# A change to a kernel

A Trainium2 kernel in raw Bass. Each change is traced through the code before it is run; then its result is given, and at the end why.

## The inputs

From the reference program:

~~~python
kernel_name = 'mk_adj_resnorm_d4_adj_r2_ca4e2f'
~~~

The reference program's inputs, by name, type and shape:

~~~text
x: float32 [1354, 256]
adj: float32 [1354, 1354]
L0_gnn_weight: float32 [256, 256]
L1_gnn_W_sa: float32 [256, 256]
L1_gnn_a_sa: float32 [1, 512]
L1_gnn_W_gcnb: float32 [256, 256]
L1_gnn_b_gcnb: float32 [256]
L1_gnn_Wa: float32 [1, 512]
L1_gnn_ba: float32 [1]
L1_gnn_Wb: float32 [1, 512]
L1_gnn_bb: float32 [1]
L2_gnn_W: float32 [256, 256]
L2_gnn_b: float32 [256]
L3_gnn_W_stack: float32 [2, 256, 512]
~~~

## The kernel

This version passes the check below. Parts that the changes do not touch are left out, as marked.

~~~python
from contextlib import ExitStack
import concourse.bass as bass
from concourse import mybir
F32 = mybir.dt.float32
BF16 = mybir.dt.bfloat16
F32R = mybir.dt.float32r
ALU = mybir.AluOpType
ACT = mybir.ActivationFunctionType
AX = mybir.AxisListType
P = 128
BANK = 512
LN_EPS = 1e-5
ATTN_EPS = 1e-5
SLOPE = 0.01
# ... lines 15 to 17 left out
        self.sem = sem
class Own:
    def __init__(self, eng, sem):
        self.eng, self.sem, self.n = eng, sem, 0
# ... lines 22 to 25 left out
    def link(self, ins):
        self.eng.wait_ge(self.sem, self.mark(ins))
def gnn_stack(nc, x, adj, w0, w_sa, a_sa, w_gcn, b_gcn, wa, ba, wb, bb, w2, b2, w3, out):
    N, D = x.shape
    T = -(-N // P)
    FULL = N // P
    TAIL = N - FULL * P
    NP = T * P
    KD = D // P
    assert D == 2 * P and T - FULL == 1 and w3.shape[0] == 2
    CH = [(c, min(c + BANK, N)) for c in range(0, N, BANK)]
    NC = len(CH)
    EB = BANK // P
    BANKS_T = -(-T // EB)
    RING = 4
# ... lines 41 to 51 stand in the diff
        return g * EB, min(g * EB + EB, T)
    ctx = ExitStack()
    with ctx:
# ... lines 55 to 57 left out
        def sem(name):
            return Count(ctx.enter_context(nc.semaphore(name)))
        adjT = sb("adjT", [P, T, NP])
        x_all = sb("x_all", [P, T, D])
        xs = sb("xs", [P, 2, D])
        vbuf = sb("vbuf", [P, 4, D])
        ident = sb("ident", [P, P])
        identb = sb("identb", [P, P], BF16)
        ones = sb("ones", [P, P])
# ... lines 67 to 76 left out
        es = early("es", 8 * BANK, [P, 2, BANK])
        W2 = sb("W2", [P, KD, D])
        W2_base = nc.sbuf_base - KD * D * 4
        W3 = sb("W3", [P, 2, KD, 2 * D])
# ... lines 81 to 102 left out
        rden = sb("rden", [P, G, EB])
# ... lines 104 to 107 left out
        LONG = NP * 4
        SLOT = T * D * 4
        FEAT = -(-T * 2 * (D + 2) * 4 // 32) * 32
        at_e, at_z = 0, FEAT
        at_h, at_x, at_p = at_z + SLOT, at_z + 2 * SLOT, at_z + 3 * SLOT
        at_n = at_p + SLOT
        at_s = at_n + LONG
        at_m = at_s + LONG
# ... lines 116 to 120 left out
        def at(name, offset, shape, dt=F32):
            return nc.alloc_sbuf_tensor_at(name, shape, dt, offset=base + offset)
# ... lines 123 to 141 left out
        cT = at("cT", at_h, [P, KD, NP])
        xb = at("xb", at_x, [P, T, D])
        xp5 = at("xp5", at_p, [P, T, D])
        nslb = at("nslb", at_n, [P, NP])
        esumb = at("esumb", at_s, [P, NP])
        mask_at = [at_m + b * LONG for b in range(3)] + [at_n, at_g, at_s]
        maskT = [at(f"maskT{b}", o, [P, NP], F32R) for b, o in enumerate(mask_at)]
        signs = at("signs", at_g, [P, 2, NP], BF16)
        M3 = at("M3", at_w, [P, 2, KD, D])
        W3T = at("W3T", at_e + 3 * LONG + 8 * D, [P, 2, KD, D])
# ... lines 152 to 161 stand in the diff
        def bankb(b):
            return psum[:, b, :].bitcast(BF16)
        adj_in = [sem("adj_in_0"), sem("adj_in_1"), sem("adj_in_2")]
# ... lines 165 to 178 left out
        class Norm:
            def __init__(s, n):
                s.var_ready, s.rstd_ready, s.x_ready = sem(n + "_var_ready"), sem(n + "_rstd_ready"), sem(n + "_x_ready")
        NA, NB, NM = Norm("binary"), Norm("attn"), Norm("mean")
# ... lines 183 to 196 left out
        class Ready:
            xT_ready, proj_ready = sem("mean_xT_ready"), sem("mean_proj_ready")
        C = Ready
        q_done, qT_ready, s_done, st_ready, rm_step = sem("q_done"), sem("qT_ready"), sem("s_done"), sem("st_ready"), sem("rm_step")
        max_turned, negmax_ready, dgm_ready, max_ready = (
# ... lines 202 to 207 stand in the diff
        NG = Norm("gat")
        block = ctx.enter_context(nc.Block())
        def chunk(g):
# ... lines 211 to 217 stand in the diff
        def tiles_to(g):
            return sum(len(tiles(n)) for n in range(g))
        @block.sync
        def _(sp):
# ... lines 222 to 226 left out
            for g in range(BANKS_T):
                t0, t1 = grp(g)
                t1 = min(t1, FULL)
                sp.dma_start(x_all[:, t0:t1, :], x[t0 * P:t1 * P, :].rearrange("(t p) d -> p t d", p=P)).then_inc(x_in[g].sem, 16)
            sp.wait_ge(pads_zero.sem, 1)
            sp.dma_start(x_all[0:64, FULL, :], x[FULL * P:FULL * P + 64, :]).then_inc(x_in[BANKS_T - 1].sem, 16)
            sp.dma_start(x_all[64:TAIL, FULL, :], x[FULL * P + 64:N, :]).then_inc(x_in[BANKS_T - 1].sem, 16)
# ... lines 234 to 238 left out
            sp.dma_start(adj_rows[64:TAIL, b, 0:N], adj[FULL * P + 64:N, :]).then_inc(adj_in_tail.sem, 16)
            sp.dma_start(W2[:, :, :], w2.rearrange("(k p) n -> p k n", p=P)).then_inc(late_in.sem, 16)
            for l in range(2):
                sp.dma_start(W3[:, l, :, :], w3[l].rearrange("(k p) n -> p k n", p=P)).then_inc(late_in.sem, 16)
# ... lines 243 to 259 left out
        def _(pool):
            nc.gpsimd.memset(ident[:, :], 0.0).then_inc(pool_chain.sem, 1)
# ... lines 262 to 281 left out
            def rsqrt(nm, i):
                r = kk(i)
                pool.wait_ge(nm.var_ready.sem, i + 1)
                nc.gpsimd.tensor_tensor(rstd[0:r, i % 4, :], veps[0:r, i % 4, :], nhalf[0:r, :], ALU.pow)\
                    .then_inc(nm.rstd_ready.sem, 1)
            for i in range(T):
                rsqrt(NA, i)
            for i in range(T):
                r = kk(i)
                pool.wait_ge(NA.x_ready.sem, T)
                nc.gpsimd.tensor_scalar(xp5[0:r, i, :], x_all[0:r, i, :], 0.5, 1.0, ALU.add, ALU.mult).then_inc(xp5_ready.sem, 1)
# ... lines 293 to 306 left out
            def add_bias2(i):
                r = kk(i)
                pool.wait_ge(b2_scaled.sem, i + 1)
                nc.gpsimd.tensor_tensor(bias2[0:r, i, :], bias2[0:r, i, :], x_all[0:r, i, :], ALU.add).then_inc(xb2_ready.sem, 1)
# ... lines 311 to 316 left out
            def add_probs(g, j):
# ... lines 318 to 320 left out
                if j == 0:
                    if g >= 2:
                        pool.wait_ge(gat_den.sem, g - 1)
                    nc.gpsimd.tensor_copy(e, buf(g)[:, 0, 0:w]).then_inc(es_added.sem, 1)
                else:
                    pool.wait_ge(es_added.sem, g * T + j)
                    nc.gpsimd.tensor_tensor(es[0:r, g % 2, 0:w], es[0:r, g % 2, 0:w], buf(g)[0:r, j, 0:w], ALU.add)\
                        .then_inc(es_added.sem, 1)
            for g in range(G - 2):
                for j in range(T):
# ... lines 331 to 345 stand in the diff
            own = Own(act, act_own.sem)
            act.dma_start(w0n[:, :, :], w0.rearrange("(k p) d -> p k d", p=P)).then_inc(w0_in.sem, 16)
            def adj_evac(i):
                if i >= PARTS:
                    act.wait_ge(agga_done.sem, i - PARTS + 1)
                for g in range(BANKS_T):
                    k0, k1 = grp(g)
                    act.wait_ge(adjT_turned.sem, i * BANKS_T + g + 1)
                    src = bank((i % 2) * BANKS_T + g, 0, (k1 - k0) * P).rearrange("p (k n) -> p k n", n=P)
                    nc.scalar.activation(adjT[:, k0:k1, i * P:(i + 1) * P], src, ACT.Copy)
                    nc.scalar.activation(hi[:, i % PARTS, k0:k1, :], src, ACT.Copy).then_inc(adjT_banks_read.sem, 1)
# ... lines 357 to 360 left out
            nc.scalar.activation(w0T[:, :, :], bankb(7)[:, 0:KD * D].rearrange("p (k n) -> p k n", k=KD),
                                 ACT.Copy).then_inc(w0T_ready.sem, 1)
            for g in range(BANKS_T):
                t0, t1 = grp(g)
                act.wait_ge(pos_ps.sem, g + 1)
                nc.scalar.activation(posT[:, :, t0 * P:t1 * P],
                                     bankb(3 + g).rearrange("p (k n) -> p k n", k=KD)[:, :, 0:(t1 - t0) * P],
                                     ACT.Copy).then_inc(posT_ready.sem, 1)
            for i in range(1, T):
                adj_evac(i)
            def degree(n, rows, src, dst):
                act.wait_ge(act_own.sem, own.mark(nc.scalar.activation(signs[0:rows, n % 2, 0:N], src, ACT.Sign)))
# ... lines 373 to 421 left out
            def w3T_evac(l):
                if l == 1:
                    act.wait_ge(m3_ps.sem, 1)
                for half in range(2):
                    act.wait_ge(w3_turned.sem, 2 * l + half + 1)
                    nc.scalar.activation(W3T[:, half, :, :], bank(half).rearrange("p (k n) -> p k n", k=KD),
                                         ACT.Copy).then_inc(w3T_ready.sem, 1)
            def m3_evac(l):
                act.wait_ge(m3_ps.sem, l + 1)
                nc.scalar.activation(M3[:, l, :, :], bank(2).rearrange("p (k n) -> p k n", k=KD),
                                     ACT.Copy).then_inc(m3_ready.sem, 1)
            def gate(i):
                r = kk(i)
                act.wait_ge(gate_in.sem, i + 1)
                nc.scalar.activation(vbuf[0:r, i % 4, :], vbuf[0:r, i % 4, :], ACT.Tanh, scale=0.5).then_inc(gate_ready.sem, 1)
            def high_half(i):
                r = kk(i)
                act.wait_ge(NB.x_ready.sem, i + 1)
                nc.scalar.activation(xhl[0:r, i, 0, :], x_all[0:r, i, :], ACT.Copy).then_inc(xh_ready.sem, 1)
            def scale_b2(i):
# ... lines 442 to 445 left out
                nc.scalar.activation(bias2[0:r, i, :], b2b[0:r, :], ACT.Copy, scale=brow[0:r, i:i + 1]).then_inc(b2_scaled.sem, 1)
# ... lines 447 to 457 left out
            for c, (c0, c1) in enumerate(CH):
                for m in range(KD):
                    act.wait_ge(c_done.sem, c * KD + m + 1)
                    nc.scalar.activation(cT[:, m, c0:c1], bank(c * KD + m, 0, c1 - c0), ACT.Copy).then_inc(cT_ready.sem, 1)
            def xT_evac(i):
                r = kk(i)
                act.wait_ge(c_turned.sem, i + 1)
                nc.scalar.activation(xT[0][:, :, i * P:i * P + r], bank(2 + i % 2, 0, KD * P)
                                     .rearrange("p (k n) -> p k n", k=KD)[:, :, 0:r], ACT.Copy).then_inc(C.xT_ready.sem, 1)
            def wh_evac(i):
                r = kk(i)
                act.wait_ge(wh_done.sem, i + 1)
                nc.scalar.activation(Wh[0][0:r, i, :], psum[0:r, 5, 0:D], ACT.Copy).then_inc(C.proj_ready.sem, 1)
            def q_evac(g):
# ... lines 472 to 484 stand in the diff
                if g >= 1:
                    act.wait_ge(max_ready.sem, g)
                for n, i in enumerate(tiles(g)):
                    r = kk(i)
                    nc.scalar.activation(dg[0:r, n, :], ident[0:r, :], ACT.Copy, scale=negmax[0:r, n:n + 1]).then_inc(dgm_ready.sem, 1)
            def exp_probs(g, j):
                r, w = kk(j), chunk(g)[2]
                act.wait_ge(sub_done.sem, g * T + j + 1)
                nc.scalar.activation(buf(g)[0:r, j, 0:w], buf(g)[0:r, j, 0:w], ACT.Exp).then_inc(prob_ready.sem, 1)
# ... lines 494 to 500 stand in the diff
                    act.wait_ge(rden_spread.sem, g)
                for n, i in enumerate(tiles(g)):
                    r = kk(i)
                    nc.scalar.activation(dgd[0:r, n, :], ident[0:r, :], ACT.Copy, scale=rden[0:r, g, n:n + 1]).then_inc(dgd_ready.sem, 1)
            def rdb_evac(g):
                w = chunk(g)[2]
                act.wait_ge(rden_spread.sem, g + 1)
                if g >= 1:
                    act.wait_ge(gat_read.sem, g)
# ... lines 510 to 517 stand in the diff
                if s >= 1:
                    wh_evac(s - 1)
                if s == 6:
                    q_evac(0)
                if s >= 7:
                    st_copy(0, s - 7)
# ... lines 524 to 608 stand in the diff
            own.link(nc.vector.memset(x_all[:, FULL, :], 0.0))
            nc.vector.memset(adj_rows[:, :, N:NP], 0.0).then_inc(pads_zero.sem, 1)
# ... lines 611 to 613 left out
            own.link(nc.vector.memset(Ub[:, :, :, :], 0.0))
            dve.wait_ge(w0_in.sem, 16)
            own.link(nc.vector.tensor_scalar(w0neg[:, :, :], w0n[:, :, :], 0.0, None, ALU.is_lt))
# ... lines 617 to 626 left out
            def positive(g):
                t0, t1 = grp(g)
                dve.wait_ge(x_in[g].sem, 48 if g == BANKS_T - 1 else 16)
                nc.vector.tensor_scalar(pos[:, t0:t1, :], x_all[:, t0:t1, :], 0.0, None, ALU.is_gt).then_inc(pos_ready.sem, 1)
# ... lines 631 to 651 left out
            def norm_stats(nm, i, v):
                r = kk(i)
                own.link(nc.vector.bn_stats(stats[0:r, i % 4, :], v))
                nc.vector.memset(idle[:, :], 0.0)
                own.link(nc.vector.bn_aggr(mv[0:r, i % 4, :], stats[0:r, i % 4, :]))
                nc.vector.tensor_scalar(veps[0:r, i % 4, :], mv[0:r, i % 4, 1:2], LN_EPS, None, ALU.add).then_inc(nm.var_ready.sem, 1)
# ... lines 658 to 797 left out
            def run_max(g, j):
                r, w, n = kk(j), chunk(g)[2], g * T + j
                m, src = rm[0:r, g % 2, 0:w], psum[0:r, SB[n % 3], 0:w]
                dve.wait_ge(s_done.sem, n + 1)
                if j == 0:
                    if g >= 2:
                        dve.wait_ge(max_turned.sem, g - 1)
                    nc.vector.tensor_copy(m, src).then_inc(rm_step.sem, 1)
                else:
                    dve.wait_ge(rm_step.sem, n)
                    nc.vector.tensor_tensor(m, src, m, ALU.max).then_inc(rm_step.sem, 1)
            def max_reduce(g):
                dve.wait_ge(max_turned.sem, g + 1)
                if g >= 1:
                    dve.wait_ge(dgm_ready.sem, tiles_to(g))
                whole = [i for i in tiles(g) if kk(i) == P]
                last = nc.vector.tensor_reduce(negmax[:, 0:len(whole)], bank(6, 0, len(whole) * P).rearrange("p (t n) -> p t n", n=P),
                                               AX.X, ALU.max, negate=True)
                if len(whole) < len(tiles(g)):
                    n = len(whole)
                    last = nc.vector.tensor_reduce(negmax[0:TAIL, n:n + 1], psum[0:TAIL, 6, n * P:(n + 1) * P], AX.X, ALU.max, negate=True)
                last.then_inc(negmax_ready.sem, 1)
            def soft_step(g, j):
                c0, c1, w = chunk(g)
                if j < T:
                    r = kk(j)
                    if j == 0:
                        dve.wait_ge(max_ready.sem, g + 1)
                    dve.wait_ge(st_ready.sem, g * T + j + 1)
                    nc.vector.tensor_tensor(buf(g)[0:r, j, 0:w], buf(g)[0:r, j, 0:w], psum[0:r, 7, 0:w], ALU.add).then_inc(sub_done.sem, 1)
                if j >= 2:
                    r = kk(j - 2)
                    dve.wait_ge(es_added.sem, g * T + j - 1)
                    nc.vector.tensor_tensor(buf(g)[0:r, j - 2, 0:w], buf(g)[0:r, j - 2, 0:w], adjT[0:r, j - 2, c0:c1], ALU.mult)\
                        .then_inc(pt_ready.sem, 1)
            def rden_cols(g):
# ... lines 834 to 866 stand in the diff
            def finish_out(i):
                r = kk(i)
                if i >= 2:
                    dve.wait_ge(out_done[i % 2].sem, 16 * (i // 2))
                dve.wait_ge(NG.rstd_ready.sem, i + 1)
                nc.vector.tensor_scalar(xs[0:r, i % 2, :], vbuf[0:r, i % 4, :], mv[0:r, i % 4, 0:1], rstd[0:r, i % 4, :], ALU.subtract,
# ... lines 873 to 950 stand in the diff
            pe.wait_ge(ident_ready.sem, 2)
            def adj_turn(i):
# ... lines 953 to 1038 left out
            def spread_left(c):
                c0, c1 = CH[c]
# ... lines 1041 to 1160 left out
            def c_proj(i):
                r = kk(i)
                pe.wait_ge(cT_ready.sem, KD * ((i * P) // BANK + 1))
                if i == 0:
                    pe.wait_ge(gate_in.sem, T)
                if i >= 2:
                    pe.wait_ge(NM.var_ready.sem, i - 1)
# ... lines 1168 to 1171 left out
            def turn_mean(i):
                r = kk(i)
                pe.wait_ge(NM.x_ready.sem, i + 1)
                if i >= 2:
                    pe.wait_ge(C.xT_ready.sem, i - 1)
                if i == 0:
                    pe.wait_ge(cT_ready.sem, NC * KD)
# ... lines 1179 to 1181 left out
            def wh_mean(i):
                r = kk(i)
                pe.wait_ge(C.xT_ready.sem, i + 1)
                if i >= 1:
                    pe.wait_ge(C.proj_ready.sem, i)
                for k in range(KD):
                    last = nc.tensor.matmul(psum[0:r, 5, 0:D], xT[0][:, k, i * P:i * P + r], W3[:, 0, k, 0:D],
                                            start=(k == 0), stop=(k == KD - 1))
                last.then_inc(wh_done.sem, 1)
            def q_mul(g):
                l = g // NC
                c0, c1, w = chunk(g)
                if l == 0:
                    pe.wait_ge(C.xT_ready.sem, tiles(g)[-1] + 1)
                else:
                    pe.wait_ge(xT1_ready.sem, g - NC + 1)
# ... lines 1198 to 1214 stand in the diff
                l, r, n = g // NC, kk(j), g * T + j
                c0, c1, w = chunk(g)
                if j == 0:
                    pe.wait_ge(qT_ready.sem, KD * (g + 1))
                if l == 0:
                    pe.wait_ge(C.xT_ready.sem, j + 1)
                else:
# ... lines 1222 to 1227 stand in the diff
                last.then_inc(s_done.sem, 1)
            def max_turn(g):
# ... lines 1230 to 1238 stand in the diff
                last.then_inc(max_turned.sem, 1)
# ... lines 1240 to 1245 stand in the diff
                    r = kk(i)
                    pe.wait_ge(dgm_ready.sem, tiles_to(g) + n + 1)
                    last = nc.tensor.matmul(bank(7, n * P, n * P + r), ones[0:r, :], dg[0:r, n, 0:r], start=True, stop=True)
                last.then_inc(max_ready.sem, 1)
            def sum_t(g, j):
                r, w = kk(j), chunk(g)[2]
                pe.wait_ge(pt_ready.sem, g * T + j + 1)
                if j == 0:
                    if g >= 1:
# ... lines 1255 to 1280 stand in the diff
                    last = nc.tensor.matmul(bank(6, n * P, n * P + r), ones[0:r, :], dgd[0:r, n, 0:r], start=True, stop=True)
                last.then_inc(rden_spread.sem, 1)
            def wh1(i):
                r = kk(i)
                pe.wait_ge(xT1_ready.sem, (i * P) // BANK + 1)
# ... lines 1286 to 1318 stand in the diff
                if s < T:
                    turn_mean(s)
                if s + 4 < T:
# ... lines 1322 to 1324 left out
                if s == 6:
                    q_mul(0)
                if s >= 7:
                    s_tile(0, s - 7)
# ... lines 1329 to 1403 stand in the diff
    import numpy as _np
    import concourse.bacc as _bacc
    from concourse import mybir as _mybir
# ... lines 1407 to 1417 left out
~~~

## The check

Each version is built for the chip and then run in the instruction-level simulator with its race detector on. The run must end, and the outputs must be finite and agree with the reference within bounds. A version can fail by a data race, a semaphore race, a deadlock, NaN or inf, wrong values, a read of memory that it has not written, or a refusal by the build. The simulator fills memory that was never written with NaN and refuses most reads of bytes that still belong to an earlier tile.

## Change 1, to the kernel above

~~~diff
--- before.py
+++ after.py
@@ -41,11 +41,13 @@
     MASKS = 6
     PARTS = 3
     XW = [6, 7, 3, 4, 5, 6]
-    LATE = {2: 2, 5: 3, 8: 4}
-    RM2 = [0, 0, 0, 0, 2, 1, 2, 2, 1, 1, 1]
-    QB = [0, 5, 2, 5, 5, 5]
+    QB = [(0, 1), (2, 3), (5, 0), (0, 1), (0, 1), (2, 3)]
     SB = [0, 1, 4]
     G = 2 * NC
+    LEAD_S = 4
+    CROSS = 2 * EB
+    WB = [5, 7, 5, 7, 5, 7, 5, 7, 5, 6, 5]
+    YB = [5, 5, 5, 5, 5, 2, 5, 2]
     def kk(k):
         return P if k < FULL else TAIL
     def grp(g):
@@ -152,10 +154,11 @@
         Wh = [at("Wh0", 0, [P, T, D]), at("Wh1", at_h, [P, T, D])]
         xT = [at("xT0", SLOT, [P, KD, NP]), at("xT1", at_z, [P, KD, NP])]
         QT = at("QT", at_x, [P, KD, NP])
-        ST = [at("ST0", at_p, [P, T, BANK]), at("ST1", at_m, [P, T, BANK]), at("ST2", 0, [P, T, BANK])]
+        ST = [at("ST0", at_p, [P, T, BANK]), at("ST1", at_m, [P, T, BANK])]
         rdb = nc.alloc_sbuf_tensor_at("rdb", [P, BANK], F32, offset=dots_base)
         dgd = nc.alloc_sbuf_tensor_at("dgd", [P, EB, P], F32, offset=W2_base)
-        x1n = at("x1n", at_x, [P, T, D])
+        x1n = at("x1n", 0, [P, T - CROSS, D])
+        tmp2 = at("tmp2", 4 * D * EB, [P, KD, BANK])
         psum = ctx.enter_context(nc.psum_tensor("psum", [P, 8, BANK], F32))
         def bank(b, lo_=0, hi_=BANK):
             return psum[:, b, lo_:hi_]
@@ -202,6 +205,7 @@
             sem("max_turned"), sem("negmax_ready"), sem("dgm_ready"), sem("max_ready"))
         sub_done, prob_ready, es_added, pt_ready = sem("sub_done"), sem("prob_ready"), sem("es_added"), sem("pt_ready")
         sum_done, gat_den, gat_read, xT1_ready = sem("sum_done"), sem("gat_den"), sem("gat_read"), sem("xT1_ready")
+        yT_ready, y_turned, y_read = sem("yT_ready"), sem("y_turned"), sem("y_read")
         rden_ready, dgd_ready, rden_spread, rdb_ready = sem("rden_ready"), sem("dgd_ready"), sem("rden_spread"), sem("rdb_ready")
         wh1_done, wh1_ready, x1_turned, x1n_ready, out_ready = (
             sem("wh1_done"), sem("wh1_ready"), sem("x1_turned"), sem("x1n_ready"), sem("out_ready"))
@@ -211,7 +215,7 @@
             c0, c1 = CH[g % NC]
             return c0, c1, c1 - c0
         def buf(g):
-            return ST[2] if g == G - 1 else ST[g % 2]
+            return ST[g % 2]
         def tiles(g):
             c0, c1, _ = chunk(g)
             return range(c0 // P, -(-c1 // P))
@@ -331,15 +335,13 @@
                     add_probs(g, j)
             for j in range(T):
                 add_probs(G - 2, j)
-                if j == 6:
-                    rsqrt(NG, 0)
-                if j == 9:
-                    rsqrt(NG, 1)
+                if 6 <= j < 6 + EB:
+                    rsqrt(NG, j - 6)
             for j in range(T):
                 add_probs(G - 1, j)
-                if j in LATE:
-                    rsqrt(NG, LATE[j])
-            for i in range(2 + len(LATE), T):
+                if 5 <= j < 5 + EB:
+                    rsqrt(NG, EB + j - 5)
+            for i in range(CROSS, T):
                 rsqrt(NG, i)
         @block.scalar
         def _(act):
@@ -472,13 +474,13 @@
                 c0, c1, w = chunk(g)
                 for m in range(KD):
                     act.wait_ge(q_done.sem, g * KD + m + 1)
-                    nc.scalar.activation(QT[:, m, c0:c1], bank(QB[g] + m, 0, w), ACT.Copy).then_inc(qT_ready.sem, 1)
+                    nc.scalar.activation(QT[:, m, c0:c1], bank(QB[g][m], 0, w), ACT.Copy).then_inc(qT_ready.sem, 1)
             def st_copy(g, j):
                 r, w = kk(j), chunk(g)[2]
                 n = g * T + j
                 act.wait_ge(rm_step.sem, n + 1)
                 if j == 0 and g >= 2:
-                    act.wait_ge(sum_done.sem, min(g - 1, NC))
+                    act.wait_ge(sum_done.sem, g - 1)
                 nc.scalar.activation(buf(g)[0:r, j, 0:w], psum[0:r, SB[n % 3], 0:w], ACT.Copy).then_inc(st_ready.sem, 1)
             def max_diag(g):
                 act.wait_ge(negmax_ready.sem, g + 1)
@@ -494,7 +496,7 @@
             def wh1_evac(i):
                 r = kk(i)
                 act.wait_ge(wh1_done.sem, i + 1)
-                nc.scalar.activation(Wh[1][0:r, i, :], psum[0:r, 2 + i % 2, 0:D], ACT.Copy).then_inc(wh1_ready.sem, 1)
+                nc.scalar.activation(Wh[1][0:r, i, :], psum[0:r, WB[i], 0:D], ACT.Copy).then_inc(wh1_ready.sem, 1)
             def den_diag(g):
                 act.wait_ge(rden_ready.sem, g + 1)
                 if g >= 1:
@@ -510,8 +512,11 @@
                 nc.scalar.activation(rdb[:, 0:w], bank(6, 0, w), ACT.Copy).then_inc(rdb_ready.sem, 1)
             def x1_copy(i):
                 r = kk(i)
-                act.wait_ge(x1_turned.sem, i + 1)
-                nc.scalar.activation(x1n[0:r, i, :], psum[0:r, i % 2, 0:D], ACT.Copy).then_inc(x1n_ready.sem, 1)
+                act.wait_ge(x1_turned.sem, i - CROSS + 1)
+                if i == CROSS:
+                    act.wait_ge(sum_done.sem, NC)
+                nc.scalar.activation(x1n[0:r, i - CROSS, :], psum[0:r, 5, 0:D], ACT.Copy)\
+                    .then_inc(x1n_ready.sem, 1)
             for s in range(T + 1):
                 if s < T:
                     xT_evac(s)
@@ -524,85 +529,61 @@
             for j in range(T - 6, T):
                 st_copy(0, j)
             q_evac(1)
+            max_diag(0)
             q_evac(2)
-            for j in range(3):
-                st_copy(1, j)
-            max_diag(0)
-            st_copy(1, 3)
-            st_copy(1, 4)
-            for j in range(T):
-                exp_probs(0, j)
-                if j + 5 < T:
-                    st_copy(1, j + 5)
-            max_diag(1)
-            for j in range(4):
-                exp_probs(1, j)
-            den_diag(0)
-            n = 0
-            for j in range(4, T):
-                exp_probs(1, j)
-                if j == 6:
-                    rdb_evac(0)
-                for _ in range(RM2[j]):
-                    st_copy(2, n)
-                    n += 1
-            while n < T:
-                st_copy(2, n)
-                n += 1
+            def both(g, s):
+                st_copy(g + 1, s)
+                exp_probs(g, s)
+            for g in (0, 1):
+                for s in range(T):
+                    both(g, s)
+                    if g == 1 and s == 0:
+                        den_diag(0)
+                    if g == 1 and s == 2:
+                        rdb_evac(0)
+                max_diag(g + 1)
             q_evac(3)
-            max_diag(2)
-            for j in range(T):
-                exp_probs(2, j)
-            den_diag(1)
-            st_copy(3, 0)
-            st_copy(3, 1)
-            rdb_evac(1)
-            st_copy(3, 2)
-            st_copy(3, 3)
+            for s in range(CROSS):
+                both(2, s)
+                if s == 0:
+                    den_diag(1)
+                if s == 2:
+                    rdb_evac(1)
+            for s in range(CROSS, T):
+                exp_probs(2, s)
             den_diag(2)
-            st_copy(3, 4)
-            st_copy(3, 5)
+            q_evac(4)
+            for i in range(2):
+                wh1_evac(i)
             rdb_evac(2)
-            for j in range(6, T):
+            for i in range(2, 4):
+                wh1_evac(i)
+            for j in range(CROSS, T):
                 st_copy(3, j)
-            for i in range(4):
+            for i in range(4, 6):
                 wh1_evac(i)
+            q_evac(5)
             max_diag(3)
-            for i in range(4, T):
+            for i in range(6, T):
                 wh1_evac(i)
-            for j in range(7):
-                exp_probs(3, j)
-            q_evac(4)
-            for j in range(7, T):
-                exp_probs(3, j)
-                st_copy(4, j - 7)
-            for j in range(T - 7, T):
-                st_copy(4, j)
-            q_evac(5)
-            for j in range(4):
-                st_copy(5, j)
+            for s in range(T):
+                both(3, s)
+                if LEAD_S <= s < LEAD_S + T - CROSS:
+                    x1_copy(CROSS + s - LEAD_S)
             max_diag(4)
-            for j in range(4, 7):
-                st_copy(5, j)
-            for j in range(T):
-                if j + 7 < T:
-                    st_copy(5, j + 7)
-                exp_probs(4, j)
-                if j == 4:
-                    x1_copy(0)
-                    x1_copy(1)
-                if j == 8:
-                    x1_copy(2)
-            x1_copy(3)
+            for s in range(T):
+                both(4, s)
+                if s == 0:
+                    den_diag(3)
+                if s == 2:
+                    rdb_evac(3)
             max_diag(5)
             for j in range(T):
                 exp_probs(5, j)
-                if j == 4:
-                    x1_copy(4)
-                if j == 7:
-                    x1_copy(5)
-            for i in range(6, T):
-                x1_copy(i)
+                if j == 0:
+                    den_diag(4)
+                if j == 2:
+                    rdb_evac(4)
         @block.vector
         def _(dve):
             own = Own(dve, dve_own.sem)
@@ -834,33 +815,41 @@
                 dve.wait_ge(gat_den.sem, g + 1)
                 whole = [n for n in tiles(g) if kk(n) == P]
                 n = len(whole)
-                last = nc.vector.reciprocal(rden[:, g, 0:n], bank(5, 0, n))
+                last = nc.vector.reciprocal(rden[:, g, 0:n], bank(6, 0, n))
                 if n < len(tiles(g)):
-                    last = nc.vector.reciprocal(rden[0:TAIL, g, n:n + 1], psum[0:TAIL, 5, n:n + 1])
+                    last = nc.vector.reciprocal(rden[0:TAIL, g, n:n + 1], psum[0:TAIL, 6, n:n + 1])
                 last.then_inc(rden_ready.sem, 1)
             def finish_t(g):
+                l = g // NC
                 c0, c1, w = chunk(g)
-                t = vbuf[:, :, :].rearrange("p (k a) n -> p k (a n)", k=KD)[:, :, 0:w]
+                t = (tmp2[:, :, :] if l else vbuf[:, :, :].rearrange("p (k a) n -> p k (a n)", k=KD))[:, :, 0:w]
                 dve.wait_ge(rdb_ready.sem, g + 1)
                 dve.wait_ge(sum_done.sem, g + 1)
                 nc.vector.tensor_tensor(t, psum[:, 2:4, 0:w], rdb[:, 0:w].unsqueeze(1).to_broadcast([P, KD, w]), ALU.mult)\
                     .then_inc(gat_read.sem, 1)
                 dve.wait_ge(gat_read.sem, g + 1)
-                own.link(nc.vector.tensor_tensor(t, t, xT[0][:, :, c0:c1], ALU.add))
-                nc.vector.scalar_tensor_tensor(out=xT[1][:, :, c0:c1], in0=t, scalar=SLOPE, in1=t, op0=ALU.mult, op1=ALU.max)\
-                    .then_inc(xT1_ready.sem, 1)
+                own.link(nc.vector.tensor_tensor(t, t, xT[l][:, :, c0:c1], ALU.add))
+                if l:
+                    nc.vector.scalar_tensor_tensor(out=QT[:, :, c0:c1], in0=t, scalar=SLOPE, in1=t, op0=ALU.mult, op1=ALU.max)\
+                        .then_inc(yT_ready.sem, 1)
+                else:
+                    nc.vector.scalar_tensor_tensor(out=xT[1][:, :, c0:c1], in0=t, scalar=SLOPE, in1=t, op0=ALU.mult, op1=ALU.max)\
+                        .then_inc(xT1_ready.sem, 1)
+            def finish_y(i):
+                r = kk(i)
+                v = vbuf[0:r, i % 4, :]
+                dve.wait_ge(y_turned.sem, i + 1)
+                nc.vector.tensor_tensor(v, psum[0:r, YB[i], 0:D], x_all[0:r, i, :], ALU.add)\
+                    .then_inc(y_read.sem, 1)
+                dve.wait_ge(y_read.sem, i + 1)
+                norm_stats(NG, i, v)
             def finish_n(i):
-                r, g = kk(i), NC + (i * P) // BANK
+                r, n = kk(i), i - CROSS
                 v = vbuf[0:r, i % 4, :]
-                if i == tiles(g)[0]:
-                    rden_cols(g)
-                    dve.wait_ge(rden_ready.sem, g + 1)
-                dve.wait_ge(x1n_ready.sem, i + 1)
-                dve.wait_ge(sum_done.sem, NC + i + 1)
-                n = i - tiles(g)[0]
-                nc.vector.scalar_tensor_tensor(out=v, in0=psum[0:r, 2 + i % 2, 0:D], scalar=rden[0:r, g, n:n + 1],
-                                               in1=x1n[0:r, i, :], op0=ALU.mult, op1=ALU.add).then_inc(gat_read.sem, 1)
-                dve.wait_ge(gat_read.sem, NC + i + 1)
+                dve.wait_ge(x1n_ready.sem, n + 1)
+                dve.wait_ge(sum_done.sem, G + n)
+                own.link(nc.vector.scalar_tensor_tensor(out=v, in0=psum[0:r, SB[n], 0:D], scalar=rden[0:r, G - 1, n:n + 1],
+                                                        in1=x1n[0:r, n, :], op0=ALU.mult, op1=ALU.add))
                 own.link(nc.vector.scalar_tensor_tensor(out=v, in0=v, scalar=SLOPE, in1=v, op0=ALU.mult, op1=ALU.max))
                 own.link(nc.vector.tensor_tensor(v, v, x_all[0:r, i, :], ALU.add))
                 norm_stats(NG, i, v)
@@ -873,78 +862,62 @@
                                         ALU.mult).then_inc(out_ready.sem, 1)
             for j in range(T):
                 run_max(0, j)
-            for j in range(3):
-                run_max(1, j)
             max_reduce(0)
-            run_max(1, 3)
-            run_max(1, 4)
-            for j in range(T + 2):
-                soft_step(0, j)
-                if j + 5 < T:
-                    run_max(1, j + 5)
-            max_reduce(1)
-            for j in range(4):
-                soft_step(1, j)
-            rden_cols(0)
-            n = 0
-            for j in range(4, T + 2):
-                soft_step(1, j)
-                if j == 6:
-                    finish_t(0)
-                for _ in range(RM2[j] if j < T else 0):
-                    run_max(2, n)
-                    n += 1
-            while n < T:
-                run_max(2, n)
-                n += 1
-            max_reduce(2)
-            for j in range(T + 2):
-                soft_step(2, j)
-            rden_cols(1)
-            run_max(3, 0)
-            run_max(3, 1)
-            finish_t(1)
-            run_max(3, 2)
-            run_max(3, 3)
+            def both(g, s):
+                if s < T:
+                    run_max(g + 1, s)
+                soft_step(g, s)
+            for g in (0, 1):
+                for s in range(T + 2):
+                    both(g, s)
+                    if g == 1 and s == 0:
+                        rden_cols(0)
+                    if g == 1 and s == 2:
+                        finish_t(0)
+                max_reduce(g + 1)
+            for s in range(CROSS):
+                both(2, s)
+                if s == 0:
+                    rden_cols(1)
+                if s == 2:
+                    finish_t(1)
+            for s in range(CROSS, T + 2):
+                soft_step(2, s)
             rden_cols(2)
-            run_max(3, 4)
-            run_max(3, 5)
             finish_t(2)
-            for j in range(6, T):
+            for j in range(CROSS, T):
                 run_max(3, j)
             max_reduce(3)
-            for j in range(T + 2):
-                soft_step(3, j)
-                if j >= 7 and j < T:
-                    run_max(4, j - 7)
-            for j in range(T - 7, T):
-                run_max(4, j)
-            for j in range(4):
-                run_max(5, j)
+            for s in range(T + 2):
+                both(3, s)
             max_reduce(4)
-            for j in range(4, 7):
-                run_max(5, j)
-            for j in range(T + 2):
-                if j + 7 < T:
-                    run_max(5, j + 7)
-                soft_step(4, j)
-                if j == 6:
-                    finish_n(0)
-                if j == 7:
-                    finish_out(0)
-                if j == 9:
-                    finish_n(1)
-                if j == 10:
-                    finish_out(1)
+            for s in range(T + 2):
+                both(4, s)
+                if s == 0:
+                    rden_cols(3)
+                if s == 2:
+                    finish_t(3)
+                if 6 <= s < 6 + EB:
+                    finish_y(s - 6)
+                if 7 <= s < 7 + EB:
+                    finish_out(s - 7)
             max_reduce(5)
-            for j in range(T + 2):
-                soft_step(5, j)
-                if j in LATE:
-                    finish_n(LATE[j])
-                if j - 1 in LATE:
-                    finish_out(LATE[j - 1])
-            for i in range(2 + len(LATE), T):
-                finish_n(i)
+            for s in range(T + 2):
+                soft_step(5, s)
+                if s == 0:
+                    rden_cols(4)
+                if s == 3:
+                    finish_t(4)
+                if 5 <= s < 5 + EB:
+                    finish_y(EB + s - 5)
+                if 6 <= s < 6 + EB:
+                    finish_out(EB + s - 6)
+            rden_cols(5)
+            dve.wait_ge(rden_ready.sem, G)
+            finish_n(CROSS)
+            for i in range(CROSS, T):
+                if i + 1 < T:
+                    finish_n(i + 1)
                 finish_out(i)
         @block.tensor
         def _(pe):
@@ -1198,17 +1171,19 @@
                 if g == 0:
                     pe.wait_ge(cT_ready.sem, NC * KD)
                 if g == 1:
+                    pe.wait_ge(C.xT_ready.sem, T)
+                if g == 2:
                     pe.wait_ge(C.proj_ready.sem, T)
-                    pe.wait_ge(NM.var_ready.sem, T)
+                    pe.wait_ge(st_ready.sem, T - 1)
                 if g == 3:
-                    pe.wait_ge(rdb_ready.sem, 1)
-                if g >= 4:
-                    pe.wait_ge(rdb_ready.sem, NC)
-                    pe.wait_ge(negmax_ready.sem, 4)
-                    pe.wait_ge(qT_ready.sem, KD * g)
+                    pe.wait_ge(st_ready.sem, NC * T)
+                if g == 4:
+                    pe.wait_ge(st_ready.sem, NC * T + CROSS)
+                if g == 5:
+                    pe.wait_ge(gat_read.sem, NC)
                 for m in range(KD):
                     for k in range(KD):
-                        last = nc.tensor.matmul(bank(QB[g] + m, 0, w), M3[:, l, k, m * P:(m + 1) * P], xT[l][:, k, c0:c1],
+                        last = nc.tensor.matmul(bank(QB[g][m], 0, w), M3[:, l, k, m * P:(m + 1) * P], xT[l][:, k, c0:c1],
                                                 start=(k == 0), stop=(k == KD - 1))
                     last.then_inc(q_done.sem, 1)
             def s_tile(g, j):
@@ -1222,6 +1197,10 @@
                     pe.wait_ge(xT1_ready.sem, (j * P) // BANK + 1)
                 if n >= 3:
                     pe.wait_ge(st_ready.sem, n - 2)
+                if g == 1 and j == 1:
+                    pe.wait_ge(qT_ready.sem, KD * 3)
+                if g == 3 and j == CROSS + 1:
+                    pe.wait_ge(qT_ready.sem, KD * 5)
                 for k in range(KD):
                     last = nc.tensor.matmul(psum[0:r, SB[n % 3], 0:w], xT[l][:, k, j * P:j * P + r], QT[:, k, c0:c1],
                                             start=(k == 0), stop=(k == KD - 1))
@@ -1230,9 +1209,12 @@
                 pe.wait_ge(rm_step.sem, T * (g + 1))
                 if g >= 1:
                     pe.wait_ge(negmax_ready.sem, g)
-                pe.wait_ge(qT_ready.sem, KD * [3, 3, 4, 4, 6, 6][g])
-                if 2 <= g <= 3:
-                    pe.wait_ge(rdb_ready.sem, g - 1 if g == 2 else NC)
+                if g == 0:
+                    pe.wait_ge(NM.var_ready.sem, T)
+                if g == NC + 1:
+                    pe.wait_ge(wh1_ready.sem, T)
+                if g >= 2:
+                    pe.wait_ge(rdb_ready.sem, [1, 3, 3, 4][g - 2])
                 for n, i in enumerate(tiles(g)):
                     r = kk(i)
                     last = nc.tensor.transpose(psum[0:r, 6, n * P:(n + 1) * P], rm[:, g % 2, n * P:n * P + r], ident[:, :])
@@ -1240,6 +1222,8 @@
             def max_spread(g):
                 if g >= 1:
                     pe.wait_ge(sub_done.sem, T * g)
+                    if g == NC:
+                        pe.wait_ge(wh1_ready.sem, CROSS)
                 else:
                     pe.wait_ge(NM.var_ready.sem, T)
                 for n, i in enumerate(tiles(g)):
@@ -1255,26 +1239,25 @@
                         pe.wait_ge(gat_read.sem, g)
                     else:
                         pe.wait_ge(C.proj_ready.sem, T)
-                        pe.wait_ge(qT_ready.sem, KD * NC)
+                        pe.wait_ge(qT_ready.sem, KD * 2)
+                    if g == NC:
+                        pe.wait_ge(qT_ready.sem, KD * G)
+                        pe.wait_ge(wh1_ready.sem, T)
                 for m in range(KD):
-                    last = nc.tensor.matmul(bank(2 + m, 0, w), Wh[0][0:r, j, m * P:(m + 1) * P], buf(g)[0:r, j, 0:w],
+                    last = nc.tensor.matmul(bank(2 + m, 0, w), Wh[g // NC][0:r, j, m * P:(m + 1) * P], buf(g)[0:r, j, 0:w],
                                             start=(j == 0), stop=(j == T - 1))
                 if j == T - 1:
                     last.then_inc(sum_done.sem, 1)
             def den(g):
                 pe.wait_ge(es_added.sem, T * (g + 1))
-                pe.wait_ge(qT_ready.sem, KD * [3, 4, 4, 6, 6, 6][g])
+                pe.wait_ge(negmax_ready.sem, [2, 3, 3, 5, 6, 6][g])
                 if g >= 1:
-                    pe.wait_ge(rden_ready.sem, g)
+                    pe.wait_ge(rdb_ready.sem, min(g, G - 1))
                 for n, i in enumerate(tiles(g)):
                     r = kk(i)
-                    last = nc.tensor.matmul(psum[0:r, 5, n:n + 1], es[:, g % 2, n * P:n * P + r], ones[:, 0:1], start=True, stop=True)
+                    last = nc.tensor.matmul(psum[0:r, 6, n:n + 1], es[:, g % 2, n * P:n * P + r], ones[:, 0:1], start=True, stop=True)
                 last.then_inc(gat_den.sem, 1)
             def spread_rden(g):
-                pe.wait_ge(negmax_ready.sem, min(g + 2, NC))
-                if g >= 1:
-                    pe.wait_ge(rdb_ready.sem, g)
-                pe.wait_ge(qT_ready.sem, KD * [3, 4, 4][g])
                 for n, i in enumerate(tiles(g)):
                     r = kk(i)
                     pe.wait_ge(dgd_ready.sem, tiles_to(g) + n + 1)
@@ -1286,33 +1269,50 @@
                 if i >= 2:
                     pe.wait_ge(wh1_ready.sem, i - 1)
                 else:
-                    pe.wait_ge(gat_read.sem, NC)
+                    pe.wait_ge(qT_ready.sem, KD * NC)
+                    pe.wait_ge(sub_done.sem, NC * T)
+                if WB[i] == 6:
+                    pe.wait_ge(negmax_ready.sem, NC + 1)
                 for k in range(KD):
-                    last = nc.tensor.matmul(psum[0:r, 2 + i % 2, 0:D], xT[1][:, k, i * P:i * P + r], W3[:, 1, k, 0:D],
+                    last = nc.tensor.matmul(psum[0:r, WB[i], 0:D], xT[1][:, k, i * P:i * P + r], W3[:, 1, k, 0:D],
                                             start=(k == 0), stop=(k == KD - 1))
                 last.then_inc(wh1_done.sem, 1)
             def turn_x1(i):
                 r = kk(i)
-                pe.wait_ge(st_ready.sem, G * T)
-                if i >= 2:
-                    pe.wait_ge(x1n_ready.sem, i - 1)
+                pe.wait_ge(xT1_ready.sem, NC)
+                pe.wait_ge(wh1_ready.sem, T)
+                if i > CROSS:
+                    pe.wait_ge(x1n_ready.sem, i - CROSS)
                 for k in range(KD):
-                    last = nc.tensor.transpose(psum[0:r, i % 2, k * P:(k + 1) * P], xT[1][:, k, i * P:i * P + r], ident[:, :])
+                    last = nc.tensor.transpose(psum[0:r, 5, k * P:(k + 1) * P],
+                                               xT[1][:, k, i * P:i * P + r], ident[:, :])
                 last.then_inc(x1_turned.sem, 1)
-            def sum_n(i):
-                r, g = kk(i), NC + (i * P) // BANK
-                b = 2 + i % 2
-                n = i - tiles(g)[0]
-                pe.wait_ge(gat_read.sem, NC + max(i - 1, 0))
+            def turn_y(i):
+                r = kk(i)
+                pe.wait_ge(yT_ready.sem, (i * P) // BANK + 1)
                 if i == 0:
-                    pe.wait_ge(wh1_ready.sem, T)
-                for j in range(T):
-                    q = kk(j)
-                    if n == 0:
-                        pe.wait_ge(pt_ready.sem, g * T + j + 1)
-                    last = nc.tensor.matmul(psum[0:r, b, 0:D], buf(g)[0:q, j, n * P:n * P + r], Wh[1][0:q, j, :],
+                    pe.wait_ge(x1n_ready.sem, T - CROSS)
+                elif i <= EB:
+                    pe.wait_ge(y_read.sem, i)
+                else:
+                    pe.wait_ge(y_read.sem, i - 1)
+                if YB[i] == 2:
+                    pe.wait_ge(gat_read.sem, G - 1)
+                for k in range(KD):
+                    last = nc.tensor.transpose(psum[0:r, YB[i], k * P:(k + 1) * P],
+                                               QT[:, k, i * P:i * P + r], ident[:, :])
+                last.then_inc(y_turned.sem, 1)
+            def sum_last(j):
+                q = kk(j)
+                pe.wait_ge(pt_ready.sem, (G - 1) * T + j + 1)
+                if j == 0:
+                    pe.wait_ge(st_ready.sem, G * T)
+                for n, i in enumerate(range(CROSS, T)):
+                    r = kk(i)
+                    last = nc.tensor.matmul(psum[0:r, SB[n], 0:D], buf(G - 1)[0:q, j, n * P:n * P + r], Wh[1][0:q, j, :],
                                             start=(j == 0), stop=(j == T - 1))
-                last.then_inc(sum_done.sem, 1)
+                    if j == T - 1:
+                        last.then_inc(sum_done.sem, 1)
             for i in range(4):
                 c_proj(i)
             for s in range(T + 1):
@@ -1329,75 +1329,95 @@
             for j in range(T - 6, T):
                 s_tile(0, j)
             q_mul(1)
+            max_turn(0)
             q_mul(2)
-            for j in range(T):
-                s_tile(1, j)
-                if j == 2:
-                    max_turn(0)
-                if j == 4:
-                    max_spread(0)
+            s_tile(1, 0)
+            max_spread(0)
+            for s in range(1, LEAD_S):
+                s_tile(1, s)
             for j in range(T):
                 sum_t(0, j)
-                if j == 3:
+                if j + LEAD_S < T:
+                    s_tile(1, j + LEAD_S)
+                if j == T - LEAD_S:
                     max_turn(1)
-                if j == 5:
+                if j == T - 2:
                     max_spread(1)
             den(0)
-            for j in range(T):
-                s_tile(2, j)
-                if j == 1:
+            for s in range(LEAD_S):
+                s_tile(2, s)
+                if s == 1:
                     spread_rden(0)
-            q_mul(3)
             for j in range(T):
                 sum_t(1, j)
-                if j == 3:
+                if j + LEAD_S < T:
+                    s_tile(2, j + LEAD_S)
+                if j == T - LEAD_S:
                     max_turn(2)
-                if j == 5:
+                if j == T - 2:
                     max_spread(2)
+                    q_mul(3)
             den(1)
-            s_tile(3, 0)
-            s_tile(3, 1)
-            spread_rden(1)
-            s_tile(3, 2)
-            s_tile(3, 3)
+            for s in range(LEAD_S):
+                s_tile(3, s)
+                if s == 1:
+                    spread_rden(1)
             for j in range(T):
                 sum_t(2, j)
+                if j + LEAD_S < CROSS:
+                    s_tile(3, j + LEAD_S)
             den(2)
-            s_tile(3, 4)
-            s_tile(3, 5)
+            q_mul(4)
+            wh1(0)
             spread_rden(2)
-            for j in range(6, T):
+            for i in range(1, 4):
+                wh1(i)
+            for j in range(CROSS, T):
                 s_tile(3, j)
-            for i in range(4):
+            wh1(4)
+            wh1(5)
+            q_mul(5)
+            max_turn(3)
+            wh1(6)
+            wh1(7)
+            max_spread(3)
+            for i in range(CROSS, T):
                 wh1(i)
-            max_turn(3)
-            for i in range(4, 7):
-                wh1(i)
-            max_spread(3)
-            for i in range(7, T):
-                wh1(i)
-            q_mul(4)
+            for s in range(LEAD_S):
+                s_tile(4, s)
             for j in range(T):
-                s_tile(4, j)
-            q_mul(5)
+                sum_t(3, j)
+                if j + LEAD_S < T:
+                    s_tile(4, j + LEAD_S)
+                if j < T - CROSS:
+                    turn_x1(CROSS + j)
+                if j == T - LEAD_S:
+                    max_turn(4)
+                if j == T - 2:
+                    max_spread(4)
+            den(3)
+            for s in range(LEAD_S):
+                s_tile(5, s)
+                if s == 1:
+                    spread_rden(3)
             for j in range(T):
-                s_tile(5, j)
-                if j == 3:
-                    max_turn(4)
-                if j == 6:
-                    max_spread(4)
-            turn_x1(0)
-            turn_x1(1)
-            for g in range(NC, G):
-                den(g)
-                for i in tiles(g):
-                    sum_n(i)
-                    if i + 2 < T:
-                        turn_x1(i + 2)
-                    if i == 1:
-                        max_turn(5)
-                    if i == 2:
-                        max_spread(5)
+                sum_t(4, j)
+                if j + LEAD_S < T:
+                    s_tile(5, j + LEAD_S)
+                if 2 <= j < 2 + EB:
+                    turn_y(j - 2)
+                if j == T - LEAD_S:
+                    max_turn(5)
+                if j == T - 2:
+                    max_spread(5)
+            den(4)
+            for j in range(T):
+                sum_last(j)
+                if j == 0:
+                    spread_rden(4)
+                if 3 <= j < 3 + EB:
+                    turn_y(EB + j - 3)
+            den(5)
 _INS = ['x', 'adj', 'L0_gnn_weight', 'L1_gnn_W_sa', 'L1_gnn_a_sa', 'L1_gnn_W_gcnb', 'L1_gnn_b_gcnb', 'L1_gnn_Wa',
         'L1_gnn_ba', 'L1_gnn_Wb', 'L1_gnn_bb', 'L2_gnn_W', 'L2_gnn_b', 'L3_gnn_W_stack']
 def kernel(**inputs):
~~~

### Trace

1. Diff by hunk, in order.
- Constants: `LATE` and `RM2` dropped; QB becomes bank pairs; LEAD_S=4, CROSS=8; WB and YB are bank tables.
- Buffers: ST2 goes; x1n moves to offset 0 with 3 tiles; tmp2 sits at 4096.
- Semaphores: yT_ready, y_turned, y_read added. `buf` is now `ST[g % 2]`.
- Pool: rsqrt(NG) placed inside the g=4 and g=5 loops.
- ACT: q_evac banks, st_copy's sum_done wait, wh1_evac banks, x1_copy, whole order.
- DVE: rden_cols on bank 6, finish_t for both layers, finish_y, finish_n, order.
- PE: q_mul, s_tile, max_turn, max_spread, sum_t, den, spread_rden, wh1, turn_x1, turn_y, sum_last, order.

2. Sizes. The eleven-entry tables give T=11, the six-entry ones G=6, NC=3. tiles() gives 4, 4, 3 tiles, so tiles_to = 0, 4, 8, 11, 15, 19. SLOT=11264 and FEAT=22720. Wh0 spans 0..11264, xT0 11264..22528, xT1 22720..33984, Wh1 up to 45248, QT up to 56512, ST0 56512..79040, ST1 starts at 79040 (at_m). None of these overlap. x1n is 0..3072 and tmp2 4096..8192, apart from each other, both over Wh0.

3. Is Wh0 dead when x1n and tmp2 are written? Its last reader is sum_t(2). x1_copy(8) has `act.wait_ge(sum_done.sem, NC)`, and finish_t(3) waits sum_done 4 before touching tmp2. PE matmuls complete in order, as the Trainium skill's TensorE page states, so those counts cover every Wh0 read.

4. Start of the stack. q_mul(1) writes banks 2,3 after xT_ready 11. q_mul(2) writes 5 and 0 after proj_ready 11 and st_ready 10; tile n=9 was the last in bank 0, and its copy follows run_max. Next, n=11 uses bank 4 and n=12 uses bank 0, where s_tile(1,1) waits qT_ready 6. max_turn(0) carries the NM.var_ready wait dropped from q_mul(1).

5. Steady loop, g=0. DVE both(0,s) runs run_max(1,s) first; pt(j) appears at s=j+2, so it needs s_tile(1,j+2). PE has issued up to j+3 before sum_t(0,j). s_tile(1,j+4) waits st_ready 13+j, which is st_copy(1,j+1), available. At j=9 max_spread(1) waits for max_diag(1), which waits for DVE to finish s=12; that last stretch needs pool and ACT only, with max_turn(1) already issued at j=7. No cycle.

6. Bank 6 rotation: max_turn(1), max_reduce(1), den(0), reciprocal, spread_rden(0), rdb_evac(0), max_turn(2). den(0) waits negmax_ready 2; spread follows dgd_ready, itself after the reciprocal; max_turn(2) waits rdb_ready 1. For later g, den uses [3,3,5,6,6] and max_turn 3,3,4; den(5) waits rdb_ready 5. spread_rden's own waits were removed, but den and rden_ready imply them.

7. Handover g=1 to g=2. spread_rden(0) needs den_diag(0), after exp(1,0); DVE runs rden_cols(0) after run_max(2,0), whose s_tile comes first on PE. finish_t(0) at s=2 needs run_max(2,2), issued after the spread. sum_t(1,0) waits gat_read 1. The same pattern holds for g=2: s_tile(3,4) waits xT1_ready 2 from finish_t(1).

8. Layer crossing. q_mul(3) takes banks 0,1 after st_ready 33. DVE and ACT stop at tile 8 of g=3. q_mul(4) waits st_ready 41: tile n=39 was in bank 0 and n=40 in bank 1. n=41 goes to bank 4; n=42 in bank 0 waits qT_ready 10. Could ACT's order den_diag(2), q_evac(4), wh1_evac(0..1), rdb_evac(2) lock against PE's q_mul(4), wh1(0), spread_rden(2), wh1(1)? dgd_ready precedes them all, so PE runs on to wh1(1). q_mul(5) on banks 2,3 waits gat_read 3.

9. wh1 banks. wh1(0) on 5 waits qT_ready 6; wh1(1) on 7 is covered by sub_done 33 awaited in wh1(0). Later tiles wait wh1_ready i-1, which covers tile i-2. max_spread(3) on bank 7 waits wh1_ready 8; PE has issued tiles 6 and 7 by then, and ACT evacuates them right after max_diag(3). wh1(9) on bank 6 waits negmax_ready 4; max_turn(4) waits wh1_ready 11.

10. g=3. sum_t(3,0) waits qT_ready 12 and wh1_ready 11. turn_x1(8..10) use bank 5 after wh1_ready 11. turn_x1(9) waits x1_copy(8), placed after ACT's both(3,4). That needs s_tile(4,4), issued at j=0 before turn_x1(8). Tile 10 likewise needs s_tile(4,5), issued at j=1. This closes without a lock.

11. QT reused as the y buffer: does finish_t(3) overwrite columns still read? It writes chunk 0 after sum_done 4, behind all s_tile(3); s_tile(4) reads chunk 1, s_tile(5) chunk 2. finish_t(4) writes chunk 1 after sum_done 5. Chunk 2 is never overwritten.

12. turn_y with g=4. turn_y(0) at PE j=2 needs yT_ready 1 from DVE s=2. finish_y(0) is at s=6, needing run_max(5,6), issued before turn_y(0). turn_y(1) waits y_read 1, then s_tile(5,8) follows in time for s=8. Pool's rsqrt(0) after add 6 waits finish_y(0); DVE needs es_added for tile 7 only at s=9. finish_out(0) at s=7 gets its rstd.

13. g=5. pt(3) occurs in soft_step(5,5) ahead of finish_y(4), so sum_last(3) and turn_y(4) can run. Bank 2 for tile 5 waits gat_read 5; tile 6 on bank 5 waits y_read 5, tile 7 on bank 2 waits y_read 6. rdb_evac(4) needs spread_rden(4), after sum_last(0), whose pt comes at s=2, before finish_t(4) at s=3.

14. Tail. sum_last opens three groups in separate banks 0, 1, 4 after st_ready 66. sum_done is 5 from sum_t, then 6, 7, 8; finish_n waits G+n = 6, 7, 8. rden_cols(5) is followed by rden_ready 6. vbuf, mv and rstd slot reuse at distance four stays behind finish_out.

15. Values: finish_t adds xT[1] and applies the slope; finish_y adds x_all after the transpose, matching finish_n's formula. Each new vector op has one PSUM input. pow and out_done code is unchanged; the hidden SP output loop is not judged.

16. Weighing: no fault found. The riskiest access is x1n/tmp2 over Wh0, closed by the sum_done waits; next is the bank 5 chain, closed by wh1_ready, x1n_ready and y_read. The forecast is that the version passes.

Verdict before the run: it passes the check (chance of passing: 87 in 100).

### Result

The version passed the check.

## Why change 1 passed

A near version failed with a data race:

~~~text
PsumBankConflict: PSUM bank conflict (core 0): Activation READ(psum) and the earlier PE WRITE(psum) both use PSUM bank 5, partitions 0-31, and nothing orders them: the earlier instruction is PE instruction #1051 and engine Activation is only synchronized with PE instructions through #1046.
Prior Instruction I-4312 :  PE Matmult out=[dt.float32@psum_set+2816:[[4096, 128], [1, 256]]] in=[dt.float32@W3_set+1536:[[2048, 128], [1, 256]], dt.float32@xT1_90_set+1536:[[2816, 128], [1, 128]]] start_tensor_calc=False stop_tensor_calc=True tile_size=(128, 128) tile_position=(0, 0)  update:S[wh1_done]++1
[cut]
~~~

From that version to this one (the hunks that bear on the fault; 4 others are left out):

~~~diff
--- before.py
+++ after.py
@@ -47,4 +47,6 @@
     LEAD_S = 4
     CROSS = 2 * EB
+    WB = [5, 7, 5, 7, 5, 7, 5, 7, 5, 6, 5]
+    YB = [5, 5, 5, 5, 5, 2, 5, 2]
     def kk(k):
         return P if k < FULL else TAIL
@@ -495,5 +497,5 @@
                 r = kk(i)
                 act.wait_ge(wh1_done.sem, i + 1)
-                nc.scalar.activation(Wh[1][0:r, i, :], bank(5, (i % 2) * D, (i % 2 + 1) * D)[0:r, :], ACT.Copy).then_inc(wh1_ready.sem, 1)
+                nc.scalar.activation(Wh[1][0:r, i, :], psum[0:r, WB[i], 0:D], ACT.Copy).then_inc(wh1_ready.sem, 1)
             def den_diag(g):
                 act.wait_ge(rden_ready.sem, g + 1)
@@ -1219,4 +1223,6 @@
                 if g >= 1:
                     pe.wait_ge(sub_done.sem, T * g)
+                    if g == NC:
+                        pe.wait_ge(wh1_ready.sem, CROSS)
                 else:
                     pe.wait_ge(NM.var_ready.sem, T)
@@ -1264,8 +1270,10 @@
                     pe.wait_ge(wh1_ready.sem, i - 1)
                 else:
-                    pe.wait_ge(C.proj_ready.sem, T)
                     pe.wait_ge(qT_ready.sem, KD * NC)
+                    pe.wait_ge(sub_done.sem, NC * T)
+                if WB[i] == 6:
+                    pe.wait_ge(negmax_ready.sem, NC + 1)
                 for k in range(KD):
-                    last = nc.tensor.matmul(bank(5, (i % 2) * D, (i % 2 + 1) * D)[0:r, :], xT[1][:, k, i * P:i * P + r], W3[:, 1, k, 0:D],
+                    last = nc.tensor.matmul(psum[0:r, WB[i], 0:D], xT[1][:, k, i * P:i * P + r], W3[:, 1, k, 0:D],
                                             start=(k == 0), stop=(k == KD - 1))
                 last.then_inc(wh1_done.sem, 1)
@@ -1273,10 +1281,9 @@
                 r = kk(i)
                 pe.wait_ge(xT1_ready.sem, NC)
-                if i - CROSS < 2:
-                    pe.wait_ge(wh1_ready.sem, T)
-                else:
-                    pe.wait_ge(x1n_ready.sem, i - CROSS - 1)
+                pe.wait_ge(wh1_ready.sem, T)
+                if i > CROSS:
+                    pe.wait_ge(x1n_ready.sem, i - CROSS)
                 for k in range(KD):
-                    last = nc.tensor.transpose(bank(5, (i % 2) * D + k * P, (i % 2) * D + (k + 1) * P)[0:r, :],
+                    last = nc.tensor.transpose(psum[0:r, 5, k * P:(k + 1) * P],
                                                xT[1][:, k, i * P:i * P + r], ident[:, :])
                 last.then_inc(x1_turned.sem, 1)
@@ -1284,10 +1291,14 @@
                 r = kk(i)
                 pe.wait_ge(yT_ready.sem, (i * P) // BANK + 1)
-                if i < 2:
+                if i == 0:
                     pe.wait_ge(x1n_ready.sem, T - CROSS)
+                elif i <= EB:
+                    pe.wait_ge(y_read.sem, i)
                 else:
                     pe.wait_ge(y_read.sem, i - 1)
+                if YB[i] == 2:
+                    pe.wait_ge(gat_read.sem, G - 1)
                 for k in range(KD):
-                    last = nc.tensor.transpose(bank(5, (i % 2) * D + k * P, (i % 2) * D + (k + 1) * P)[0:r, :],
+                    last = nc.tensor.transpose(psum[0:r, YB[i], k * P:(k + 1) * P],
                                                QT[:, k, i * P:i * P + r], ident[:, :])
                 last.then_inc(y_turned.sem, 1)
~~~

The risk is a double-buffered PSUM evacuation: the PE writes tile i+1 while ScalarE still copies tile i. The near version put both tiles in halves of bank 5, `bank(5, (i % 2) * D, (i % 2 + 1) * D)`, and `wh1_ready` `i - 1` only protects tile i-2.

The printed PE instruction writes at +2816 = 5*512 + 256 with xT1 offset 1536 = 1408 + 128. That is the last matmul of wh1(1), in the upper half. The message does not print the read; it is likely wh1_evac(0). Between the two stand three matmuls of `spread_rden(2)` and the first of wh1(1), so #1046 is wh1(0)'s last, exactly what ScalarE had waited for. Disjoint columns do not help: the message names the bank and partitions 0-31, and the Trainium skill's PSUM page says two engines on one bank and quadrant collide.

Here `WB = [5, 7, 5, 7, 5, 7, 5, 7, 5, 6, 5]` puts neighbours in different banks, so `wh1_ready` `i - 1` suffices. `sub_done` `NC * T` frees bank 7 first, and `wh1_ready` `CROSS` clears it before max_spread(3). turn_x1, always on bank 5, waits for each copy with `i - CROSS`; turn_y waits `y_read` `i` for tiles 1 to 4, then alternates banks.

On a chip. No chip run of this version is shown, and a pass in the simulator leaves that open.

The trace in hindsight. The forecast was right. Step 9 decided it: from tile 2 on, tile i-2 is the last user of wh1(i)'s bank except at tile 9, on bank 6, which waits `negmax_ready` 4. Steps 10, 12 and 13 do the same for turn_x1 and turn_y. Step 16 ranks the x1n/tmp2 overlay above the bank chain, while the near run broke in the bank chain; both were closed with the right lines. Step 9 does not say that neighbouring tiles must not share a bank when each write waits only for tile i-2's copy, which is the point the near run shows. The pass settles, for the simulator only, the lock questions of steps 8, 10 and 12, and the output loop that step 15 left unjudged because it is not printed.

To carry over. When a change moves a PE-to-ScalarE or PE-to-VectorE double buffer in PSUM, check that the two tiles in flight lie in different banks (or quadrants), or that each write waits for the previous tile's read; separate column halves of one bank are not enough.
